# A change to a kernel

A Trainium2 kernel in raw Bass. Each change is traced through the code before it is run; then its result is given, and at the end why.

## The inputs

From the reference program:

~~~python
kernel_name = 'mk_vit_tower_d1_tok_img768_r4_4915f4'
~~~

The reference program's inputs, by name, type and shape:

~~~text
x: float32 [4, 3, 64, 64]
L0_tok_W0: float32 [64, 48]
L0_tok_b0: float32 [64]
L0_tok_W1: float32 [64, 192]
L0_tok_b1: float32 [64]
L0_tok_W2: float32 [64, 768]
L0_tok_b2: float32 [64]
L0_tok_Wf: float32 [192, 192]
L0_tok_bf: float32 [192]
L0_tok_idx0: int32 [4096]
L0_tok_idx1: int32 [1024]
L0_tok_idx2: int32 [256]
L0_attn_W_qkv: float32 [2304, 192]
L0_attn_W_out: float32 [192, 768]
L0_ffn_Wr: float32 [192, 8]
L0_ffn_w1: float32 [8, 192, 768]
L0_ffn_w3: float32 [8, 192, 768]
L0_ffn_w2: float32 [8, 768, 192]
L0_ffn_s1: float32 [192, 768]
L0_ffn_s3: float32 [192, 768]
L0_ffn_s2: float32 [768, 192]
~~~

## The kernel

This version passes the check below. Parts that the changes do not touch are left out, as marked.

~~~python
from contextlib import ExitStack
import numpy as np
import concourse.bass as bass
from concourse import mybir
ALU = mybir.AluOpType
ACT = mybir.ActivationFunctionType
AX = mybir.AxisListType
F32 = mybir.dt.float32
F32R = mybir.dt.float32r
I32 = mybir.dt.int32
P = 128
B = 4
CH = 3
GP = 16
EMB = 64
N1, C1 = 1024, 12
N2, C2 = 256, 48
X12 = 8 * B * C1 + 2 * B * C2
TOK = 256
N = B * TOK
NT = N // P
D = 192
KC = 2
TAIL = D - P
DW = P + 2 * TAIL
PLANES = 3
HEADS = 12
DH = 64
INNER = HEADS * DH
PAIRS = HEADS // 2
LOGIT_GAIN = 8.0
EXPERTS = 8
FF = 768
FM = FF // P
CAP = 320
CT = (P, P, CAP - 2 * P)
SLOTS = EXPERTS * CAP
DROPPED = 8192.0
SHARED_CHUNK = 512
RSQRT_START = float(0x5F3759DF)
RW = DW + 2
INIT_ROWS = 5
TRASH = N
LN_EPS = 1e-5
W13 = 2 * FF
def vit_tower(nc, ins, out):
    with ExitStack() as ctx:
        def sem(name):
            return ctx.enter_context(nc.semaphore(name))
        def sb(name, shape, dt=F32, where=ctx):
            return where.enter_context(nc.sbuf_tensor(name, shape, dt))
        slots_in = nc.dram_tensor("slots_in", [SLOTS, RW], F32, kind="Internal").ap()
        bank = ctx.enter_context(nc.psum_tensor("bank", [P, 8, 512], F32))
# ... lines 54 to 79 left out
        kz = sb("kz", [P, 2, 2, TOK], F32, early)
# ... lines 81 to 83 left out
        tok = ExitStack()
        idx0 = sb("idx0_s", [P, 2 * GP], I32, tok)
        idx12 = sb("idx12_s", [P, N1 + N2], I32, tok)
        patch_no = sb("patch_no", [P, 8 + 2], F32, tok)
# ... lines 88 to 91 left out
        x1p = sb("x1p", [B * C1, N1], F32, tok)
        g0 = sb("g0", [P, 2, GP, B * CH], F32, tok)
        s0 = sb("s0", [P, 2, B, GP * CH], F32, tok)
        s1g = sb("s1g", [P, B, 96], F32, tok)
        s2g = sb("s2g", [P, B, 96], F32, tok)
        w0t = sb("w0t", [GP * CH, EMB], F32, tok)
        w1t = sb("w1t", [96, 2, EMB], F32, tok)
        w2t = sb("w2t", [96, 8, EMB], F32, tok)
# ... lines 100 to 102 left out
        wft = sb("wft", [P, 2, D], F32, tok)
        x0t = sb("x0t", [GP * CH, 2, B, P], F32, tok)
        x1t = sb("x1t", [96, 2, B, 64], F32, tok)
        x2t = sb("x2t", [96, 8, B, 16], F32, tok)
# ... lines 107 to 111 left out
        xn = sb("xn", [P, 2, DW], F32, early)
        xt_hi = sb("xt_hi", [P, KC, TOK], F32R, early)
        xt_lo = sb("xt_lo", [P, KC, TOK], F32R, early)
        qt = sb("qt", [P, 2, TOK], F32, early)
        v = sb("v", [P, 2, INNER], F32, early)
        prob = sb("prob", [P, 2, 2, TOK], F32, early)
        prob_t = sb("prob_t", [P, 2, 2, TOK], F32, early)
        ot = sb("ot", [P, PAIRS, TOK], F32, early)
        early.close()
        late = ctx.enter_context(ExitStack())
# ... lines 122 to 149 left out
        idx12_in, x12_in = sem("idx12_in"), sem("x12_in")
        g0_in = [sem("g0_in_half0"), sem("g0_in_half1")]
        raw_in = [sem("raw_in_0"), sem("raw_in_1")]
        w2e_in = [sem("w2e_in_0"), sem("w2e_in_1")]
# ... lines 154 to 168 left out
        tok_copied = sem("tok_copied")
        fused = sem("fused")
        h_in = sem("h_in")
        wq_split = sem("wq_split")
        early_zeroed = sem("early_zeroed")
# ... lines 174 to 199 left out
        x2_hi_ready = sem("x2_hi_ready")
        x2_lo_ready = sem("x2_lo_ready")
        wr_split = sem("wr_split")
        logits_done = sem("logits_done")
        lsh_ready = sem("lsh_ready")
        ex_ready = sem("ex_ready")
        topk_ready = sem("topk_ready")
        late_zeroed = sem("late_zeroed")
        sct_done = sem("sct_done")
        sct_copied = sem("sct_copied")
        sc_lo_ready = sem("sc_lo_ready")
        rank_rows = sem("rank_rows")
        rank_read = sem("rank_read")
        slot_ready = sem("slot_ready")
        gu_done = sem("gu_done")
        gate_ready = sem("gate_ready")
        hid_ready = sem("hid_ready")
        xdt_done = sem("xdt_done")
        xd_hi_ready = sem("xd_hi_ready")
        xd_lo_ready = sem("xd_lo_ready")
        ye_done = sem("ye_done")
        ye_copied = sem("ye_copied")
        ys_done = sem("ys_done")
        ys_read = sem("ys_read")
        onehot = we[:].rearrange("p a c n -> p (a c n)")
        STEPS = ["t2", "o2", "i2_0", "i2_1", "t1", "o1", "t0_0", "a_0", "t0_1", "a_1"]
        STEP = {s: i + 1 for i, s in enumerate(STEPS)}
        NPRE = 6
        X2_BANK = (6, 7, 6, 1)
        MSTEPS = [(c, m) for c in range(N // SHARED_CHUNK) for m in range(FM)]
        GROUPS = [(k, g) for k in range(2) for g in range(NT // 4)]
        block = ctx.enter_context(nc.Block())
        @block.sync
        def _(sp):
            sp.dma_start(idx0[:], ins["idx0"]).then_inc(idx_in, 16)
            sp.dma_start(idx12[:], ins["idx12"].broadcast_to((P, N1 + N2))).then_inc(idx12_in, 16)
            sp.dma_start(patch_no[:], ins["patch_no"]).then_inc(idx12_in, 16)
            sp.dma_start(x12[:], ins["x12"]).then_inc(x12_in, 16)
            raw_qkv = raw[:].rearrange("p a c -> p (a c)")[:, 0:KC * 3 * INNER]
            for dst, src in ((ident, "ident"), (w2t, "w2t"), (w1t, "w1t"), (w0t, "w0t"), (i1m, "i1m"), (i2m, "i2m"),
                             (bcat, "bcat"), (wft, "wft"), (tri, "tri"), (iota8, "iota8"), (token_no, "token_no"),
                             (trash_no, "trash_no")):
                sp.dma_start(dst[:], ins[src]).then_inc(consts_in, 16)
            sp.dma_start(wr_raw[:], ins["wr"]).then_inc(wr_in, 16)
            sp.dma_start(raw_qkv, ins["wqkv"]).then_inc(wqkv_in, 16)
            sp.dma_start(wo[:], ins["wo"]).then_inc(wo_in, 16)
            sp.dma_start(w2s[:], ins["w2"][EXPERTS]).then_inc(w2s_in, 16)
            for e in range(2):
                sp.dma_start(w2e[:, e], ins["w2"][e]).then_inc(w2e_in[e], 16)
            sp.wait_ge(empty_ready, 2)
            rows = slots_in.rearrange("(q p r) d -> q p (r d)", p=P, r=INIT_ROWS)
            for q in range(SLOTS // (P * INIT_ROWS)):
                sp.dma_start(rows[q], empty[:].rearrange("p r d -> p (r d)")).then_inc(slots_empty, 16)
            sp.dma_start(out[TRASH:TRASH + CAP].rearrange("(p r) d -> p r d", r=INIT_ROWS),
                         empty[0:CAP // INIT_ROWS, :, 0:D]).then_inc(out_base, 16)
            sp.wait_ge(wq_split, 2)
            sp.dma_start(raw[:, 0], ins["w13"][EXPERTS]).then_inc(raw_in[0], 16)
            sp.dma_start(raw[:, 1], ins["w13"][0]).then_inc(raw_in[1], 16)
            sp.wait_ge(raw_split, 1)
            sp.dma_start(raw[:, 0], ins["w13"][1]).then_inc(raw_in[0], 16)
            sp.wait_ge(scattered, 16 * 2 * NT)
            def load_slots(e, par):
                full = slots_in[bass.ds(e * CAP, 2 * P), :].rearrange("(t p) d -> p t d", p=P)
                sp.dma_start(xd[:, par, 0:2, :], full).then_inc(xd_in[par], 16)
                sp.dma_start(xd[0:CT[2], par, 2, :], slots_in[bass.ds(e * CAP + 2 * P, CT[2]), :]).then_inc(xd_in[par], 16)
            def load_up(e, par):
                sp.wait_ge(raw_split, e + 2)
                sp.dma_start(raw[:, 1 - par], ins["w13"][bass.ds(e + 2, 1)].rearrange("o p c -> (o p) c")).then_inc(raw_in[1 - par], 16)
            def load_down(e, par):
                sp.wait_ge(ye_done, 3 * e + 3)
                sp.dma_start(w2e[:, par], ins["w2"][bass.ds(e + 2, 1)].rearrange("o p m d -> (o p) m d")).then_inc(w2e_in[par], 16)
            load_slots(0, 0)
            load_slots(1, 1)
            for t in range(NT):
# ... lines 274 to 291 left out
        def _(pool):
            nc.gpsimd.memset(empty[:], 0.0).then_inc(empty_ready, 1)
            pool.wait_ge(idx_in, 16)
            for half in range(2):
                for g in range(GP):
                    c = half * GP + g
                    nc.gpsimd.indirect_dma_start(out=g0[:, half, g, :], out_offset=None, in_=ins["x0"],
                                                 in_offset=bass.IndirectOffsetOnAxis(ap=idx0[:, c:c + 1], axis=0)).then_inc(g0_in[half], 16)
            def split(n, dst):
                src = raw[:, n % 2]
                pool.wait_ge(raw_in[n % 2], 16 * (n // 2 + 1))
                nc.gpsimd.tensor_scalar(dst[:, 0:2].rearrange("p c n -> p (c n)"), src, 1.0, 0.0, ALU.mult, ALU.add).then_inc(pool_hi, 1)
                pool.wait_ge(pool_hi, n + 1)
                nc.gpsimd.tensor_tensor(dst[:, 2], src[:, 0:W13], dst[:, 0].bitcast(F32), ALU.subtract).then_inc(pool_lo, 1)
                pool.wait_ge(pool_lo, n + 1)
                nc.gpsimd.tensor_tensor(dst[TAIL:P, 1], src[TAIL:P, W13:2 * W13], dst[TAIL:P, 1].bitcast(F32), ALU.subtract).then_inc(raw_split, 1)
                pool.wait_ge(raw_split, n + 1)
            pool.wait_ge(g0_in[0], 16 * GP)
            pool.wait_ge(g0_in[1], 16 * GP)
            split(0, ws[:])
            pool.wait_ge(picked, 3)
# ... lines 313 to 327 left out
            def add_rows(e, par, before=None):
                if before is not None:
                    pool.wait_ge(added[1 - par], before)
                for s, rows in enumerate(CT):
                    pool.wait_ge(ye_copied, 3 * e + s + 1)
                    pool.sem_inc(reg_waited, 1)
                    nc.gpsimd.indirect_dma_start(out=out, out_offset=bass.IndirectOffsetOnAxis(ap=wn[0:rows, par, s, 1:2].bitcast(I32), axis=0),
                                                 in_=ye[0:rows, par, s, :], in_offset=None,
                                                 compute_op=ALU.add).then_inc(added[par], 16)
            def next_hi(e, par, landed):
                pool.wait_ge(raw_in[1 - par], 16 * landed)
                pool.wait_ge(gu_done, len(MSTEPS) + FM * e + FM)
                pool.sem_inc(reg_waited, 1)
                nc.gpsimd.tensor_scalar(we[:, par, 0:2].rearrange("p c n -> p (c n)"), raw[:, 1 - par], 1.0, 0.0, ALU.mult, ALU.add).then_inc(pool_hi, 1)
# ... lines 342 to 355 left out
        def _(pe):
            mm = nc.tensor.matmul
            def product(dst, w, x_hi, x_lo):
                mm(dst, w[:, 2], x_hi[:, 0], start=True, stop=False)
                mm(dst, w[:, 0], x_lo[:, 0], start=False, stop=False)
                mm(dst, w[:, 1], x_lo[:, 1], start=False, stop=False)
                mm(dst, w[:, 1], x_hi[:, 1], start=False, stop=False)
                return mm(dst, w[:, 0], x_hi[:, 0], start=False, stop=True)
            def product_by_token(dst, x_hi, x_lo, w):
                mm(dst, x_hi[:, 0], w[:, 2], start=True, stop=False)
                mm(dst, x_lo[:, 0], w[:, 0], start=False, stop=False)
                mm(dst, x_lo[:, 1], w[:, 1], start=False, stop=False)
                mm(dst, x_hi[:, 1], w[:, 1], start=False, stop=False)
                return mm(dst, x_hi[:, 0], w[:, 0], start=False, stop=True)
            pe.wait_ge(x12_split, 2)
            pe.wait_ge(picks, 1)
            for q in range(2):
                for i, part in enumerate((x12_lo, x12_hi)):
                    for k in range(2):
                        at = 8 * B * C1 + (k * B + 2 * q) * C2
                        t = mm(bank[0:2 * C2, 6, q * N2:(q + 1) * N2], part[:, at:at + 2 * C2], onehot[:, 8 * N1 + k * N2:8 * N1 + (k + 1) * N2],
                               start=(i == 0 and k == 0), stop=(i == 1 and k == 1))
            t.then_inc(picked, 1)
# ... lines 379 to 390 left out
            for g in range(8):
                t = mm(bank[0:EMB, 2, 0:EMB], x2t[:, g].rearrange("p b t -> p (b t)"), w2t[:, g], start=(g == 0), stop=(g == 7))
            t.then_inc(pe_tok, 1)
            pe.wait_ge(tok_copied, STEP["o2"])
            for half in range(2):
                mm(bank[0:EMB, 6 + half, :], o2s[:], i2m[:, half], start=True, stop=True).then_inc(pe_tok, 1)
            pe.wait_ge(picks, 2)
            for half in range(2):
                for i, part in enumerate((x12_lo, x12_hi)):
                    for k in range(8):
                        t = mm(bank[0:B * C1, 4 + half, :], part[:, k * B * C1:(k + 1) * B * C1],
                               onehot[:, k * N1 + half * 512:k * N1 + (half + 1) * 512], start=(i == 0 and k == 0), stop=(i == 1 and k == 7))
                t.then_inc(picked, 1)
            for half in range(2):
                pe.wait_ge(picked_copied, 2 + half)
                for j in range(4 * half, 4 * half + 4):
                    t = nc.tensor.transpose(bank[:, 0, j * B * C1:(j + 1) * B * C1], x1p[:, j * P:(j + 1) * P], ident[0:B * C1, 0:B * C1])
            t.then_inc(turned, 1)
            pe.wait_ge(grouped, 2)
            for b in range(B):
                t = nc.tensor.transpose(bank[0:96, 1, b * P:(b + 1) * P], s1g[:, b], ident[:])
            t.then_inc(pe_tok, 1)
            pe.wait_ge(tok_copied, STEP["t1"])
            for q in range(2):
                for c in range(2):
                    t = mm(bank[:, 3, q * EMB:(q + 1) * EMB], x1t[:, c, 2 * q:2 * q + 2].rearrange("p b t -> p (b t)"), w1t[:, c],
                           start=(c == 0), stop=(c == 1))
            t.then_inc(pe_tok, 1)
            pe.wait_ge(tok_copied, STEP["o1"])
            for half in range(2):
                for q in range(2):
                    mm(bank[EMB:P, 4 + half, q * TOK:(q + 1) * TOK], o1s[:, q], i1m[:, half], start=True, stop=True)
            def turn_half(half):
                pe.wait_ge(grouped_0, half + 1)
                for b in range(B):
                    t = nc.tensor.transpose(bank[0:GP * CH, half, b * P:(b + 1) * P], s0[:, half, b], ident[:])
                t.then_inc(pe_tok, 1)
            def level_0(half):
                pe.wait_ge(tok_copied, STEP[f"t0_{half}"])
                mm(bank[0:EMB, 4 + half, :], w0t[:], x0t[:, half].rearrange("p b t -> p (b t)"),
                   start=True, stop=True).then_inc(pe_tok, 1)
            def fuse(half, b, done):
                dst = bank[:, (2, 6)[half] + b // 2, b % 2 * D:(b % 2 + 1) * D]
                mm(dst, cat_a[:, half, b], wft[:, 0], start=True, stop=False)
                t = mm(dst, cat_b[:, half, b], wft[0:EMB + 1, 1], start=False, stop=True)
                if done:
                    t.then_inc(fused, 1)
            turn_half(0)
            level_0(0)
            pe.wait_ge(tok_copied, STEP["a_0"])
            fuse(0, 0, False)
            fuse(0, 1, True)
            turn_half(1)
            fuse(0, 2, False)
            fuse(0, 3, True)
            level_0(1)
            pe.wait_ge(tok_copied, STEP["a_1"])
            fuse(1, 0, False)
            fuse(1, 1, True)
            fuse(1, 2, False)
            fuse(1, 3, True)
            def turn_x(b):
                pe.wait_ge(xn_ready, b + 1)
                for c in range(KC):
                    for half in range(2):
                        t = nc.tensor.transpose(bank[:, 6, c * TOK + half * P:c * TOK + (half + 1) * P],
                                                xn[:, half, c * P:(c + 1) * P], ident[:])
                t.then_inc(xt_done, 1)
            def project(col):
                product(bank[:, 4, 0:TOK], wq[:, :, col:col + P], xt_hi, xt_lo).then_inc(proj_done, 1)
            def project_q(b, p, first=False):
                if not first:
                    pe.wait_ge(k_ready, PAIRS * b + p)
                if p == 0:
                    pe.wait_ge(xt_lo_ready, b + 1)
                project(p * P)
            def project_k(b, p):
                pe.wait_ge(q_ready, PAIRS * b + p + 1)
                project(INNER + p * P)
            def project_v(side, sh, bk):
                cols = slice(2 * INNER + side * (INNER // 2), 2 * INNER + (side + 1) * (INNER // 2))
                rows = slice(sh * P, (sh + 1) * P)
                product_by_token(bank[:, bk, 0:INNER // 2], xt_hi[:, :, rows], xt_lo[:, :, rows], wq[:, :, cols]).then_inc(vproj_done, 1)
            def scores(b, hd):
                u = HEADS * b + hd
                if hd % 2 == 0:
                    pe.wait_ge(q_ready, PAIRS * b + hd // 2 + 1)
                    pe.wait_ge(k_ready, PAIRS * b + hd // 2 + 1)
                if hd >= 2:
                    pe.wait_ge(exp_done, u - 1)
                for half in range(2):
                    t = mm(bank[:, hd % 2, half * TOK:(half + 1) * TOK], qt[:, hd // 2 % 2, half * P:(half + 1) * P],
                           kz[:, hd // 2 % 2, hd % 2], start=True, stop=True)
                t.then_inc(scores_done, 1)
            def turn_probs(b, hd):
                u = HEADS * b + hd
                pe.wait_ge(norm_done, u + 1)
                if hd >= 2:
                    pe.wait_ge(pt_ready, u - 1)
                for sh in range(2):
                    for half in range(2):
                        t = nc.tensor.transpose(bank[:, 2 + hd % 2, sh * TOK + half * P:sh * TOK + (half + 1) * P],
                                                prob[:, hd % 2, half, sh * P:(sh + 1) * P], ident[:])
                t.then_inc(pt_done, 1)
            def values(b, hd):
                u = HEADS * b + hd
                pe.wait_ge(pt_ready, u + 1)
                if hd == 0:
                    pe.wait_ge(v_ready, 4 * b + 2)
                if hd == HEADS // 2:
                    pe.wait_ge(v_ready, 4 * b + 4)
                if hd % 2 == 0 and hd:
                    pe.wait_ge(o_ready, PAIRS * b + hd // 2)
                rows = slice(hd % 2 * DH, (hd % 2 + 1) * DH)
                for sh in range(2):
                    t = mm(bank[rows, 5, 0:TOK], v[:, sh, hd * DH:(hd + 1) * DH], prob_t[:, hd % 2, sh],
                           start=(sh == 0), stop=(sh == 1))
                t.then_inc(pv_done, 1)
            def project_out(b, half, bk):
                pe.wait_ge(o_ready, PAIRS * b + PAIRS)
                for p in range(PAIRS):
                    t = mm(bank[:, bk, 0:D], ot[:, p, half * P:(half + 1) * P], wo[:, p], start=(p == 0), stop=(p == PAIRS - 1))
                t.then_inc(oproj_done, 1)
            turn_x(0)
            pe.wait_ge(wq_split, 2)
            pe.wait_ge(early_zeroed, 1)
            project_q(0, 0, first=True)
            project_v(0, 0, 7)
            project_k(0, 0)
            pe.wait_ge(xt_lo_ready, 1)
            project_v(0, 1, 6)
            project_q(0, 1)
            pe.wait_ge(wo_in, 16)
            project_k(0, 1)
            scores(0, 0)
            def image(b, last):
                for hd in range(HEADS):
                    if hd < HEADS - 1:
                        scores(b, hd + 1)
                    elif not last:
                        scores(b + 1, 0)
                    if hd < HEADS - 4:
                        (project_k if hd % 2 else project_q)(b, hd // 2 + 2)
                    elif not last:
                        (project_k if hd % 2 else project_q)(b + 1, hd // 2 - 4)
                    elif hd > HEADS - 4:
                        turn_x2(hd - (HEADS - 3))
                    if hd == 3:
                        project_v(1, 1, 7)
                    if hd == 7 and not last:
                        pe.wait_ge(v_ready, 4 * b + 4)
                        turn_x(b + 1)
                    turn_probs(b, hd)
                    if hd == 1:
                        pe.wait_ge(v_ready, 4 * b + 2)
# ... lines 546 to 559 left out
            def turn_x2(q):
                pe.wait_ge(xn2_ready, 2 * q + 2)
                if q == 0:
                    pe.wait_ge(v_ready, 4 * B)
                if q == 2:
                    pe.wait_ge(x2_lo_ready, 1)
                for c in range(KC):
                    for i in range(2):
                        t = nc.tensor.transpose(bank[:, X2_BANK[q], c * TOK + i * P:c * TOK + (i + 1) * P],
                                                xs[:, 0, 2 * q + i, c * P:(c + 1) * P], ident[:])
                t.then_inc(x2t_done, 1)
            with pe.Fori(0, B - 1) as b:
                image(b, False)
            image(B - 1, True)
            def logits(tiles):
                for t in tiles:
                    rows = slice(t * P, (t + 1) * P)
                    x = product_by_token(bank[:, 0, t * EXPERTS:(t + 1) * EXPERTS], x2_hi[:, :, rows], x2_lo[:, :, rows], wr)
                return x
            def hidden(n, weights, m, x_hi, x_lo, cols, w):
                pair = 4 + 2 * (m % 2)
                if not (isinstance(n, int) and n < 2):
                    pe.wait_ge(hid_ready, n - 1)
                for half in range(2):
                    at = half * FF + m * P
                    t = product(bank[:, pair + half, 0:w], weights[:, :, at:at + P], x_hi[:, :, cols], x_lo[:, :, cols])
                t.then_inc(gu_done, 1)
            def shared_hidden(n):
                c, m = MSTEPS[n]
                hidden(n, ws, m, x2_hi, x2_lo, slice(c * SHARED_CHUNK, (c + 1) * SHARED_CHUNK), SHARED_CHUNK)
            pe.wait_ge(raw_split, 1)
            pe.wait_ge(wr_split, 2)
# ... lines 592 to 613 left out
            for i in range(2 * NT):
# ... lines 615 to 620 left out
                for half in range(2):
                    dst = bank[:, b0 + half, :]
                    cols = slice(half * 512, (half + 1) * 512)
                    mm(dst, oh_t[:, k, t * P:(t + 1) * P], sc_lo[:, cols], start=True, stop=False)
                    x = mm(dst, oh_t[:, k, t * P:(t + 1) * P], sc_hi[:, cols], start=False, stop=True)
                x.then_inc(rank_rows, 1)
                if i % 2 == 1 and n < len(MSTEPS):
# ... lines 628 to 635 left out
            for t in range(NT):
                if t >= 4:
                    pe.wait_ge(ys_read, t - 3)
                for m in range(FM):
                    x = mm(bank[:, t % 4, 0:D], hs[:, m, t * P:(t + 1) * P], w2s[:, m], start=(m == 0), stop=(m == FM - 1))
                x.then_inc(ys_done, 1)
            def turn_slots(e, par, first=False):
                if first:
                    pe.wait_ge(ys_read, NT)
                else:
                    pe.wait_ge(xd_lo_ready, e)
                pe.wait_ge(xd_in[par], 32 * (e // 2 + 1) if isinstance(e, int) else 32 * (e_pair[0] + 1))
                for c in range(KC):
                    for s, rows in enumerate(CT):
                        t = nc.tensor.transpose(bank[:, c, s * P:s * P + rows], xd[0:rows, par, s, c * P:(c + 1) * P],
                                                ident[0:rows, 0:rows])
                t.then_inc(xdt_done, 1)
            e_pair = [0]
            def expert(e, par, last):
                pe.wait_ge(xd_lo_ready, e + 1)
                pe.wait_ge(raw_split, e + 2)
                for m in range(FM):
                    hidden(len(MSTEPS) + FM * e + m, we[:, par], m, xd_hi, xd_lo, slice(0, CAP), CAP)
                if not last:
                    if par == 1:
# ... lines 661 to 663 left out
                pe.wait_ge(hid_ready, len(MSTEPS) + FM * e + FM)
                for s, rows in enumerate(CT):
                    if not (isinstance(e, int) and 3 * e + s < 2):
                        pe.wait_ge(ye_copied, 3 * e + s - 1)
                    for m in range(FM):
                        t = mm(bank[0:rows, 2 + (3 * par + s) % 2, 0:D], he[:, m, s * P:s * P + rows], w2e[:, par, m],
                               start=(m == 0), stop=(m == FM - 1))
                    t.then_inc(ye_done, 1)
            turn_slots(0, 0, first=True)
            e_pair_now = [0]
            expert(0, 0, False)
# ... lines 675 to 681 left out
            expert(EXPERTS - 2, 0, False)
            expert(EXPERTS - 1, 1, True)
        @block.scalar
        def _(sc):
            fn = nc.scalar.activation
            def copied(step, *ops):
                sc.wait_ge(pe_tok, STEP[step])
                for x in ops:
                    last = x()
                last.then_inc(tok_copied, 1)
            def grouped_rows(dst, src, g):
                return fn(dst.rearrange("p b (g c) -> p g b c", g=g), src.rearrange("p (g b c) -> p g b c", g=g, b=dst.shape[1]), ACT.Copy)
            sc.wait_ge(picked, 1)
            fn(x2p[:].rearrange("p q n -> p (q n)"), bank[0:2 * C2, 6, :], ACT.Copy).then_inc(picked_copied, 1)
            sc.wait_ge(turned, 1)
            for q in range(2):
                x = grouped_rows(s2g[:, 2 * q:2 * q + 2], bank[:, 7, q * 4 * C2:(q + 1) * 4 * C2], 2)
            x.then_inc(grouped, 1)
            copied("t2", lambda: fn(x2t[:].rearrange("p g b t -> p b g t"), bank[0:96, 0, :].rearrange("p (b g t) -> p b g t", b=B, g=8), ACT.Copy))
            copied("o2", lambda: fn(o2s[:], bank[0:EMB, 2, 0:EMB], ACT.Copy))
            sc.wait_ge(consts_in, 16 * 12)
            for half in range(2):
                copied(f"i2_{half}", lambda: fn(cat_b[0:EMB, half].rearrange("p b t -> p (b t)"), bank[0:EMB, 6 + half, :],
                                                ACT.Identity, bias=bcat[0:EMB, 1:2]))
            for half in range(2):
                sc.wait_ge(picked, 2 + half)
                fn(x1p[:, half * 512:(half + 1) * 512], bank[0:B * C1, 4 + half, :], ACT.Copy).then_inc(picked_copied, 1)
            sc.wait_ge(turned, 2)
            grouped_rows(s1g[:], bank[:, 0, 0:8 * B * C1], 8).then_inc(grouped, 1)
            copied("t1", lambda: fn(x1t[:].rearrange("p c b t -> p b c t"), bank[0:96, 1, :].rearrange("p (b c t) -> p b c t", b=B, c=2), ACT.Copy))
            copied("o1", lambda: fn(o1s[:].rearrange("p q e -> p (q e)"), bank[:, 3, 0:2 * EMB], ACT.Copy))
            def copy_half(half):
                copied(f"t0_{half}", lambda: fn(x0t[:, half].rearrange("p b t -> p (b t)"), bank[0:GP * CH, half, :], ACT.Copy))
            def copy_level_0(half):
                copied(f"a_{half}", lambda: fn(cat_a[:, half].rearrange("p b t -> p (b t)"), bank[:, 4 + half, :],
                                               ACT.Identity, bias=bcat[:, 0:1]))
            def copy_h(half, q):
                sc.wait_ge(fused, 2 * half + q + 1)
                fn(h[:].rearrange("p (b i) d -> p i b d", i=2)[:, half, 2 * q:2 * q + 2],
                   bank[:, (2, 6)[half] + q, 0:2 * D].rearrange("p (b d) -> p b d", b=2), ACT.Copy).then_inc(h_in, 1)
            copy_half(0)
            copy_level_0(0)
            copy_h(0, 0)
            copy_half(1)
            copy_h(0, 1)
            copy_level_0(1)
            copy_h(1, 0)
            copy_h(1, 1)
            def copy_x(b):
                sc.wait_ge(xt_done, b + 1)
                fn(xt_hi[:].rearrange("p c t -> p (c t)"), bank[:, 6, :], ACT.Copy).then_inc(xt_hi_ready, 1)
            def copy_q(b, p):
                sc.wait_ge(proj_done, HEADS * b + 2 * p + 1)
                fn(qt[:, p % 2], bank[:, 4, 0:TOK], ACT.Copy, scale=LOGIT_GAIN).then_inc(q_ready, 1)
            def copy_v(n, side, sh, bk):
                sc.wait_ge(vproj_done, n)
                fn(v[:, sh, side * (INNER // 2):(side + 1) * (INNER // 2)], bank[:, bk, 0:INNER // 2], ACT.Copy).then_inc(v_ready, 1)
            def exps(b, hd):
                sc.wait_ge(max_ready, HEADS * b + hd + 1)
                for half in range(2):
                    last = fn(prob[:, hd % 2, half], bank[:, hd % 2, half * TOK:(half + 1) * TOK], ACT.Exp,
                              bias=negmax[:, hd % 2, half:half + 1], accum_out=rowsum[:, hd % 2, half:half + 1])
                last.then_inc(exp_done, 1)
            def copy_probs(b, hd):
                u = HEADS * b + hd
                sc.wait_ge(pt_done, u + 1)
                if hd >= 2:
                    sc.wait_ge(pv_done, u - 1)
                fn(prob_t[:, hd % 2].rearrange("p s t -> p (s t)"), bank[:, 2 + hd % 2, :], ACT.Copy).then_inc(pt_ready, 1)
            def copy_o(b, p):
                sc.wait_ge(pv_done, HEADS * b + 2 * p + 2)
                fn(ot[:, p], bank[:, 5, 0:TOK], ACT.Copy).then_inc(o_ready, 1)
            copy_x(0)
            copy_q(0, 0)
            copy_v(1, 0, 0, 7)
# ... lines 757 to 787 left out
            def copy_x2(q):
                sc.wait_ge(x2t_done, q + 1)
                fn(x2_hi[:, :, q * TOK:(q + 1) * TOK], bank[:, X2_BANK[q], :].rearrange("p (c t) -> p c t", c=KC), ACT.Copy).then_inc(x2_hi_ready, 1)
            with sc.Fori(0, B - 1) as b:
                image(b, False)
            image(B - 1, True)
            def silu(n, m, w):
                sc.wait_ge(gu_done, n + 1)
                if not (isinstance(n, int) and n < 2):
                    sc.wait_ge(hid_ready, n - 1)
                fn(gate[:, m % 2, 0:w], bank[:, 4 + 2 * (m % 2), 0:w], ACT.Silu).then_inc(gate_ready, 1)
            for n in range(NPRE):
                silu(n, MSTEPS[n][1], SHARED_CHUNK)
                if n == 1:
                    copy_x2(3)
                    sc.wait_ge(xn2_ready, NT)
                    fn(xs[:, 1, :, 0:DW], xs[:, 0, :, 0:DW], ACT.Copy).then_inc(xs1_ready, 1)
                if n == 2:
                    sc.wait_ge(lsh_ready, 1)
                    fn(big[1][:], big[0][:], ACT.Exp).then_inc(ex_ready, 1)
            sc.wait_ge(late_zeroed, 3)
            sc.wait_ge(sct_done, 1)
            fn(sc_hi[0:EXPERTS], bank[0:EXPERTS, 0:2, :].rearrange("p a c -> p (a c)"), ACT.Copy).then_inc(sct_copied, 1)
            sc.wait_ge(sct_done, 2)
            fn(oh_t[0:EXPERTS, 0], bank[0:EXPERTS, 2:4, :].rearrange("p a c -> p (a c)"), ACT.Copy).then_inc(sct_copied, 1)
            sc.wait_ge(sct_done, 3)
            fn(oh_t[0:EXPERTS, 1], bank[0:EXPERTS, 0:2, :].rearrange("p a c -> p (a c)"), ACT.Copy).then_inc(sct_copied, 1)
            for n in range(NPRE, len(MSTEPS)):
                silu(n, MSTEPS[n][1], SHARED_CHUNK)
            def split_slots(e):
                sc.wait_ge(xdt_done, e + 1)
                fn(xd_hi[:], bank[:, 0:KC, 0:CAP], ACT.Copy).then_inc(xd_hi_ready, 1)
            def copy_out(e, par, stored=None):
                if stored is not None:
                    sc.wait_ge(added[par], stored)
                for s, rows in enumerate(CT):
                    sc.wait_ge(ye_done, 3 * e + s + 1)
                    fn(ye[0:rows, par, s], bank[0:rows, 2 + (3 * par + s) % 2, 0:D], ACT.Copy,
                       scale=wn[0:rows, par, s, 0:1]).then_inc(ye_copied, 1)
            def expert(e, par, last, stored=None):
                for m in range(FM):
                    silu(len(MSTEPS) + FM * e + m, m, CAP)
                if not last:
                    split_slots(e + 1)
                copy_out(e, par, stored)
# ... lines 833 to 838 left out
            expert(EXPERTS - 2, 0, False, 48 * (EXPERTS // 2 - 1))
            expert(EXPERTS - 1, 1, True, 48 * (EXPERTS // 2 - 1))
        @block.vector
        def _(vec):
# ... lines 843 to 845 left out
            def step(x):
                x.then_inc(dve, 1)
                steps[0] += 1
                vec.wait_ge(dve, offset[0] + steps[0])
# ... lines 850 to 860 left out
            nc.vector.memset(cat_b[EMB:EMB + 1].rearrange("p h b t -> p (h b t)"), 1.0)
            nc.vector.memset(kz[:].rearrange("p a b t -> p (a b t)"), 0.0).then_inc(early_zeroed, 1)
            def split_lo(src, dst, cols, signal):
                tt(dst[:, 2, cols], src[:, 0, cols], dst[:, 0, cols].bitcast(F32), ALU.subtract)
                tt(dst[TAIL:P, 1, cols], src[TAIL:P, 1, cols], dst[TAIL:P, 1, cols].bitcast(F32), ALU.subtract).then_inc(signal, 1)
            vec.wait_ge(wr_in, 16)
            nc.vector.tensor_copy(wr[:, 0:KC], wr_raw[:]).then_inc(wr_split, 1)
            vec.wait_ge(wr_split, 1)
            split_lo(wr_raw, wr, slice(0, EXPERTS), wr_split)
            vec.wait_ge(empty_ready, 1)
            vec.wait_ge(consts_in, 16 * 12)
# ... lines 872 to 875 left out
            vec.wait_ge(wq_split, 1)
            split_lo(raw_qkv, wq, slice(0, 3 * INNER), wq_split)
            def regroup(half):
                vec.wait_ge(g0_in[half], 16 * GP)
                nc.vector.tensor_copy(s0[:, half].rearrange("p b (g c) -> p b g c", g=GP),
                                      g0[:, half].rearrange("p g (b c) -> p b g c", b=B)).then_inc(grouped_0, 1)
            def inv_std_steps(m, a, n):
                cols = slice(a, a + n)
                var, y, t, half_v = ve[:, cols], rstd[:, cols], nt1[:, cols], hv[:, cols]
                yield ts(var, m[:, cols, 1], LN_EPS, None, ALU.add)
                yield ts(y.bitcast(I32), var.bitcast(I32), 1, None, ALU.arith_shift_right)
                yield ts(y.bitcast(I32), y.bitcast(I32), -1.0, RSQRT_START, ALU.mult, ALU.add)
                yield ts(half_v, var, -0.5, None, ALU.mult)
                for _ in range(3):
                    yield tt(t, y, y, ALU.mult)
                    yield tt(t, t, half_v, ALU.mult)
                    yield stt(y, t, 1.5, y, ALU.add, ALU.mult)
            def inv_std(m, a, n):
                for x in inv_std_steps(m, a, n):
                    step(x)
            def half_moments(half, images):
                for b in images:
                    c = half * B + b
                    step(nc.vector.bn_stats(stats[:, c], h[:, 2 * b + half]))
                    step(nc.vector.bn_aggr(mv[:, c], stats[:, c]))
            regroup(0)
            regroup(1)
            for q in range(2):
                vec.wait_ge(h_in, q + 1)
                half_moments(0, (2 * q, 2 * q + 1))
            inv_std(mv, 0, B)
            vec.wait_ge(h_in, 3)
            half_moments(1, (0,))
            inv_std(mv, B, 1)
            def normalize(b):
                for half in range(2):
                    t = 2 * b + half
                    m = mv[:, bass.ds(half * B + b, 1), 0]
                    r = rstd[:, bass.ds(half * B + b, 1)]
                    for to, cols in ((slice(0, D), slice(0, D)), (slice(D, DW), slice(P, D))):
                        x = ts(xn[:, half, to], h[:, bass.ds(t, 1), cols].rearrange("p o d -> p (o d)"), m, r, ALU.subtract, ALU.mult)
                x.then_inc(xn_ready, 1)
            def rest_x(b):
                vec.wait_ge(xt_hi_ready, b + 1)
                tt(xt_lo[:].rearrange("p c t -> p (c t)"), bank[:, 6, :], xt_hi[:].rearrange("p c t -> p (c t)").bitcast(F32),
                   ALU.subtract).then_inc(xt_lo_ready, 1)
            def copy_k(b, p):
                vec.wait_ge(proj_done, HEADS * b + 2 * p + 2)
                nc.vector.tensor_copy(kz[0:DH, p % 2, 0], bank[0:DH, 4, 0:TOK])
                nc.vector.tensor_copy(kz[DH:P, p % 2, 1], bank[DH:P, 4, 0:TOK]).then_inc(k_ready, 1)
            def head_max(b, hd):
                vec.wait_ge(scores_done, HEADS * b + hd + 1)
                nc.vector.tensor_reduce(negmax[:, hd % 2], bank[:, hd % 2, :].rearrange("p (h s) -> p h s", h=2), AX.X, ALU.max,
                                        negate=True).then_inc(max_ready, 1)
            def head_norm(b, hd):
                vec.wait_ge(exp_done, HEADS * b + hd + 1)
                step(nc.vector.reciprocal(rinv[:, hd % 2], rowsum[:, hd % 2]))
                for half in range(2):
                    x = ts(prob[:, hd % 2, half], prob[:, hd % 2, half], rinv[:, hd % 2, half:half + 1], None, ALU.mult)
                x.then_inc(norm_done, 1)
            normalize(0)
            rest_x(0)
            half_moments(1, (1,))
            copy_k(0, 0)
            vec.wait_ge(h_in, 4)
            half_moments(1, (2, 3))
            inv_std(mv, B + 1, B - 1)
            copy_k(0, 1)
            head_max(0, 0)
            head_norm(0, 0)
            def earlier_moments():
                for t in range(NT - 2):
                    yield nc.vector.bn_aggr(mv2[:, t], stats2[:, t])
                yield from inv_std_steps(mv2, 0, NT - 2)
            def image(b, last):
                moments = earlier_moments()
                for hd in range(HEADS):
                    if hd < HEADS - 1:
                        head_max(b, hd + 1)
                    elif not last:
                        head_max(b + 1, 0)
                    if hd in (1, 3, 5, 7):
                        copy_k(b, hd // 2 + 2)
                    if hd == 9 and not last:
                        copy_k(b + 1, 0)
                    if hd < HEADS - 1:
                        head_norm(b, hd + 1)
                    elif not last:
                        head_norm(b + 1, 0)
                        copy_k(b + 1, 1)
                    if hd == 5 and not last:
                        vec.wait_ge(xt_done, b + 1)
# ... lines 968 to 987 left out
            def normalize_2(t):
                ts(xs[:, 0, t, 0:D], h[:, t], mv2[:, t, 0:1], rstd[:, t:t + 1], ALU.subtract, ALU.mult)
                ts(xs[:, 0, t, D:DW], h[:, t, P:D], mv2[:, t, 0:1], rstd[:, t:t + 1], ALU.subtract, ALU.mult).then_inc(xn2_ready, 1)
            def rest_x2(q):
                vec.wait_ge(x2_hi_ready, q + 1)
                cols = slice(q * TOK, (q + 1) * TOK)
                tt(x2_lo[:, :, cols], bank[:, X2_BANK[q], :].rearrange("p (c t) -> p c t", c=KC), x2_hi[:, :, cols].bitcast(F32),
                   ALU.subtract).then_inc(x2_lo_ready, 1)
# ... lines 996 to 1001 left out
            offset[0] = per_image * (B - 2)
            image(B - 1, True)
            for t in (NT - 2, NT - 1):
                step(nc.vector.bn_aggr(mv2[:, t], stats2[:, t]))
# ... lines 1006 to 1008 left out
            def wide(x):
                return x.unsqueeze(2).to_broadcast([P, NT, EXPERTS])
            def mul_hidden(n, m, dst, w):
                vec.wait_ge(gate_ready, n + 1)
                tt(dst, gate[:, m % 2, 0:w], bank[:, 5 + 2 * (m % 2), 0:w], ALU.mult).then_inc(hid_ready, 1)
            done = [0]
            def shared_mul():
                n = done[0]
                if n < len(MSTEPS):
                    c, m = MSTEPS[n]
                    mul_hidden(n, m, hs[:, m, c * SHARED_CHUNK:(c + 1) * SHARED_CHUNK], SHARED_CHUNK)
                    done[0] += 1
# ... lines 1021 to 1038 left out
            def choose(k, vals, top, idx):
                step(nc.vector.tensor_reduce(top, vals, AX.X, ALU.max))
                step(tt(key, vals, wide(top), ALU.is_lt))
                step(stt(key, key, float(EXPERTS), iota8[:], ALU.mult, ALU.add))
                step(nc.vector.tensor_reduce(idx, key, AX.X, ALU.min))
                step(tt(oh[:, k], iota8[:], wide(idx), ALU.is_equal))
# ... lines 1045 to 1068 left out
            for i in range(2 * NT):
                k, t = divmod(i, NT)
                b0 = 2 - 2 * (i % 2)
                rows = bank[:, b0:b0 + 2, :].rearrange("p a c -> p (a c)")
                own = xs[:, k, t, DW:DW + 1]
                vec.wait_ge(rank_rows, i + 1)
# ... lines 1075 to 1077 left out
                if t:
                    ts(junk[:, 0:t * P], rows[:, 0:t * P], own, None, ALU.is_ge, ALU.add, rk[:, k, t, 0:1])
                ts(junk[:, t * P:N], rows[:, t * P:N], own, None, ALU.is_gt, ALU.add, rk[:, k, t, 1:2])
                stt(junk[:, N:N + P], rows[:, t * P:(t + 1) * P], own, tri[:], ALU.is_equal, ALU.mult,
                    accum_out=rk[:, k, t, 2:3]).then_inc(rank_read, 1)
                if i % 2 == 1:
# ... lines 1084 to 1099 left out
            def rest_slots(e, par, added_before=None):
                vec.wait_ge(xd_hi_ready, e + 1)
                if added_before is not None:
                    vec.wait_ge(added[par], added_before)
                nc.vector.tensor_copy(wn[:, par, 0:2], xd[:, par, 0:2, DW:RW])
                nc.vector.tensor_copy(wn[0:CT[2], par, 2], xd[0:CT[2], par, 2, DW:RW])
                tt(xd_lo[:], bank[:, 0:KC, 0:CAP], xd_hi[:].bitcast(F32), ALU.subtract).then_inc(xd_lo_ready, 1)
            def next_lo(e, par, m):
                w = W13 // (FM // 2)
                cols = slice(m // 2 * w, (m // 2 + 1) * w)
                src, dst = raw[:, par].rearrange("p (c n) -> p c n", c=KC), we[:, 1 - par]
                if m == 0:
                    vec.wait_ge(pool_hi, e + 3)
                if m % 2 == 0:
                    tt(dst[:, 2, cols], src[:, 0, cols], dst[:, 0, cols].bitcast(F32), ALU.subtract)
                else:
                    x = tt(dst[TAIL:P, 1, cols], src[TAIL:P, 1, cols], dst[TAIL:P, 1, cols].bitcast(F32), ALU.subtract)
                    if m == FM - 1:
                        x.then_inc(raw_split, 1)
            def expert(e, par, added_before=None, splits=True):
                if not (isinstance(e, int) and e == 0):
                    vec.wait_ge(ye_done, 3 * e)
                for m in range(FM):
                    mul_hidden(len(MSTEPS) + FM * e + m, m, he[:, m], CAP)
                    if splits:
                        next_lo(e, par, m)
                if not (isinstance(e, int) and e == EXPERTS - 1):
                    rest_slots(e + 1, 1 - par, added_before)
# ... lines 1128 to 1135 left out
def _interp(n_in, n_out):
    pos = (np.arange(n_out, dtype=np.float32) + np.float32(0.5)) * np.float32(n_in / n_out) - np.float32(0.5)
    pos = np.clip(pos, 0.0, n_in - 1).astype(np.float32)
    i0 = np.floor(pos).astype(np.int64)
    i1 = np.minimum(i0 + 1, n_in - 1)
    w = (pos - i0).astype(np.float32)
    m = np.zeros((n_in, n_out), np.float32)
    m[i0, np.arange(n_out)] += np.float32(1.0) - w
    m[i1, np.arange(n_out)] += w
    return m
def _layout(x, W0, b0, W1, b1, W2, b2, Wf, bf, idx0, idx1, idx2, Wqkv, Wout, Wr, w1, w3, w2, s1, s3, s2):
    def patches(p):
        n = 64 // p
        return x.reshape(B, CH, n, p, n, p).transpose(2, 4, 0, 3, 5, 1).reshape(n * n, B * p * p * CH)
# ... lines 1150 to 1154 left out
    place = np.arange(P, dtype=np.float32)[:, None]
# ... lines 1156 to 1176 left out
    rows = np.arange(P * INIT_ROWS).reshape(P, INIT_ROWS)
# ... lines 1178 to 1182 left out
    def chunks(w):
        tail = np.concatenate([w[..., P:, :], w[..., P:, :]], -2)
        return np.stack([w[..., 0:P, :], tail], -2)
# ... lines 1186 to 1193 left out
def kernel(x, L0_tok_W0, L0_tok_b0, L0_tok_W1, L0_tok_b1, L0_tok_W2, L0_tok_b2, L0_tok_Wf, L0_tok_bf,
# ... lines 1195 to 1203 left out
    ins = {k: nc.dram_tensor(f"in_{k}", a.shape, mybir.dt.from_np(a.dtype), kind="ExternalInput").ap() for k, a in arrays.items()}
    out = nc.dram_tensor("out_tokens", (N + CAP, D), F32, kind="ExternalOutput").ap()
# ... lines 1206 to 1209 left out
~~~

## The check

Each version is built for the chip and then run in the instruction-level simulator with its race detector on. The run must end, and the outputs must be finite and agree with the reference within bounds. A version can fail by a data race, a semaphore race, a deadlock, NaN or inf, wrong values, a read of memory that it has not written, or a refusal by the build. The simulator fills memory that was never written with NaN and refuses most reads of bytes that still belong to an earlier tile.

## Change 1, to the kernel above

~~~diff
--- before.py
+++ after.py
@@ -243,6 +243,7 @@
             sp.dma_start(wr_raw[:], ins["wr"]).then_inc(wr_in, 16)
             sp.dma_start(raw_qkv, ins["wqkv"]).then_inc(wqkv_in, 16)
             sp.dma_start(wo[:], ins["wo"]).then_inc(wo_in, 16)
+            sp.wait_ge(g0_in[1], 16 * GP)
             sp.dma_start(w2s[:], ins["w2"][EXPERTS]).then_inc(w2s_in, 16)
             for e in range(2):
                 sp.dma_start(w2e[:, e], ins["w2"][e]).then_inc(w2e_in[e], 16)
@@ -445,7 +446,7 @@
             fuse(0, 3, True)
             level_0(1)
             pe.wait_ge(tok_copied, STEP["a_1"])
-            fuse(1, 0, False)
+            fuse(1, 0, True)
             fuse(1, 1, True)
             fuse(1, 2, False)
             fuse(1, 3, True)
@@ -478,9 +479,10 @@
                     pe.wait_ge(k_ready, PAIRS * b + hd // 2 + 1)
                 if hd >= 2:
                     pe.wait_ge(exp_done, u - 1)
+                rows = slice(hd % 2 * DH, (hd % 2 + 1) * DH)
                 for half in range(2):
-                    t = mm(bank[:, hd % 2, half * TOK:(half + 1) * TOK], qt[:, hd // 2 % 2, half * P:(half + 1) * P],
-                           kz[:, hd // 2 % 2, hd % 2], start=True, stop=True)
+                    t = mm(bank[:, hd % 2, half * TOK:(half + 1) * TOK], qt[rows, hd // 2 % 2, half * P:(half + 1) * P],
+                           kz[rows, hd // 2 % 2, hd % 2], start=True, stop=True)
                 t.then_inc(scores_done, 1)
             def turn_probs(b, hd):
                 u = HEADS * b + hd
@@ -715,18 +717,19 @@
             def copy_level_0(half):
                 copied(f"a_{half}", lambda: fn(cat_a[:, half].rearrange("p b t -> p (b t)"), bank[:, 4 + half, :],
                                                ACT.Identity, bias=bcat[:, 0:1]))
-            def copy_h(half, q):
-                sc.wait_ge(fused, 2 * half + q + 1)
-                fn(h[:].rearrange("p (b i) d -> p i b d", i=2)[:, half, 2 * q:2 * q + 2],
-                   bank[:, (2, 6)[half] + q, 0:2 * D].rearrange("p (b d) -> p b d", b=2), ACT.Copy).then_inc(h_in, 1)
+            def copy_h(n, half, b, images):
+                sc.wait_ge(fused, n)
+                fn(h[:].rearrange("p (b i) d -> p i b d", i=2)[:, half, b:b + images],
+                   bank[:, (2, 6)[half] + b // 2, b % 2 * D:(b % 2 + images) * D].rearrange("p (b d) -> p b d", b=images), ACT.Copy).then_inc(h_in, 1)
             copy_half(0)
             copy_level_0(0)
-            copy_h(0, 0)
+            copy_h(1, 0, 0, 2)
             copy_half(1)
-            copy_h(0, 1)
+            copy_h(2, 0, 2, 2)
             copy_level_0(1)
-            copy_h(1, 0)
-            copy_h(1, 1)
+            copy_h(3, 1, 0, 1)
+            copy_h(4, 1, 1, 1)
+            copy_h(5, 1, 2, 2)
             def copy_x(b):
                 sc.wait_ge(xt_done, b + 1)
                 fn(xt_hi[:].rearrange("p c t -> p (c t)"), bank[:, 6, :], ACT.Copy).then_inc(xt_hi_ready, 1)
@@ -935,9 +938,10 @@
                 x.then_inc(norm_done, 1)
             normalize(0)
             rest_x(0)
+            vec.wait_ge(h_in, 4)
             half_moments(1, (1,))
             copy_k(0, 0)
-            vec.wait_ge(h_in, 4)
+            vec.wait_ge(h_in, 5)
             half_moments(1, (2, 3))
             inv_std(mv, B + 1, B - 1)
             copy_k(0, 1)
~~~

### Trace

1. The diff, hunk by hunk.
 - SP queue: a new `sp.wait_ge(g0_in[1], 16 * GP)` before the `w2s` and `w2e` loads.
 - PE: `fuse(1, 0, ...)` now increments `fused`. It writes bank 6.
 - PE: `scores` contracts over 64 partitions of `qt` and `kz` instead of 128, into banks 0 and 1.
 - ACT: `copy_h` takes `(n, half, b, images)`. Five calls replace four, touching `fused`, `h_in`, `h` and banks 2, 3, 6 and 7.
 - DVE: a new `wait_ge(h_in, 4)` before `half_moments(1, (1,))`, and the later wait becomes 5.

2. SP wait. Can it hang? `g0_in[1]` gets 16 increments of 16 from the Pool gathers, which is 256 = `16 * GP`. Pool needs only its own memset and `idx_in` for them, and `idx_in` comes from the first SP DMA. Every constant load, `x12` and `wqkv` stand above the new wait. The wait equals the full count, so it is met only when all gathers have landed. The loads below it are merely later, and their semaphores keep their totals. No cycle arises.

3. `scores`, values. For hd = 0, rows are 0:64, and `kz[0:64, 0, 0]` is what `copy_k` writes with `kz[0:DH, p % 2, 0]`. For hd = 1, rows are 64:128, and `kz[DH:P, p % 2, 1]` is written. The omitted halves hold only the zeros of the `kz` memset, so each dropped product is zero. hd = 11 uses slot 5 % 2 = 1, rows 64:128, the same way. Both operands start at partition 0 or at 64, which are legal row tile positions.

4. `scores`, row tiles. The Trainium skill's PSUM page warns that TensorE writes from different row tiles into one bank collide. Even heads use rows 0:64 and bank 0, and odd heads use rows 64:128 and bank 1. Adjacent matmuls on different row tiles therefore land in different banks. Reuse of bank `hd % 2` waits for `exp_done` at u - 1. This hunk holds.

5. Counts of `fused`. The calls with done=True are (0,1) → 1, (0,3) → 2, (1,0) → 3, (1,1) → 4 and (1,3) → 5. ACT waits 1, 2, 3, 4, 5 for its five copies. n = 3 reads image 0 of half 1, n = 4 reads image 1, and n = 5 reads images 2 and 3. Each requested product is complete when its count arrives.

6. Copy shapes. `copy_h(3, 1, 0, 1)` reads `bank[:, 6, 0:192]` into `h` images 0:1. `copy_h(4, 1, 1, 1)` reads `bank[:, 6, 192:384]` into images 1:2. `copy_h(5, 1, 2, 2)` reads `bank[:, 7, 0:384]` into images 2:4. Source and destination shapes are [128, 1, 192] or [128, 2, 192]. All are inside the bank, and the ACT reads of PSUM are legal.

7. `h_in` at DVE. The printed increments reach 5. Wait 1 covers (half 0, images 0,1), and wait 2 covers images 2,3. Wait 3 covers (half 1, image 0), used by `half_moments(1, (0,))` and `normalize(0)`, which read `h` tiles 0 and 1. Wait 4 precedes image 1, and wait 5 precedes images 2 and 3. The data reads of `h` are covered.

8. Bank 6 between PE and ACT during the fusion. After `fuse(1, 0, True)` makes `fused` 3, ACT may start `copy_h(3, 1, 0, 1)`, a read of bank 6 over 128 partitions. PE's next instructions are `fuse(1, 1, True)`, whose `dst` is `bank[:, 6 + 1 // 2, 192:384]`, again bank 6. Does PE wait in between? The printed lines hold no wait between the two `fuse` calls. ACT waits only for 3, not 4. Columns are disjoint, yet bank and quadrants match. The PSUM page states that two engines on one bank × quadrant collide even at disjoint columns, and asks for a guard by bank. Before the change, ACT read bank 6 only after `fused` 3 meant both images, while PE moved on to bank 7. That separation is gone.

9. The next user of bank 6. `turn_x(0)` waits `xn_ready` ≥ 1, then transposes into `bank[:, 6, 0:512]`. `xn_ready` comes from `normalize(0)`, which follows `vec.wait_ge(h_in, 3)`. Before the change `h_in` 3 meant that the read of `bank[:, 6, 0:384]` had completed. Now it means only that columns 0:192 were read. `copy_h(4, 1, 1, 1)` reads columns 192:384 and raises `h_in` to 4. Does anything make PE wait for 4? The added `vec.wait_ge(h_in, 4)` stands after `normalize(0)` and `rest_x(0)`, so it is behind the `xn_ready` increment. PE's earlier `fused` increments say nothing of ACT's progress. The transpose for c = 0, half = 1 writes columns 128:256 and the c = 1 ones write 256:512, so the very same bytes overlap a read that nothing orders.

10. Bank 7. `project_v(0, 0, 7)` comes after `project_q(0, 0, first=True)`, which waits `xt_lo_ready` ≥ 1. That needs `xt_hi_ready` from `copy_x(0)`, which is behind `copy_h(5, ...)` in ACT's strict FIFO. Bank 7 stays ordered.

11. Deadlock check of the new DVE wait. `h_in` 4 needs `fused` 4, which PE raises before `turn_x(0)`. `h_in` 5 needs `fused` 5, likewise before. `rest_x(0)` before the wait already depends on `copy_x(0)`, which ACT reaches only after its five copies. Both waits are therefore met on arrival.

12. Weighing. Steps 2 to 7, 10 and 11 leave no hang or wrong index. Two unordered pairs remain, both on bank 6. The first met is ACT's read of image 0 against PE's `fuse(1, 1)` write of the same bank, possible the moment `fused` reaches 3. The second is ACT's read of columns 192:384 against the transposes of `turn_x(0)`, a byte overlap. The race detector should report one of these before any value comparison. The left-out parts of `image` and `expert` come after this point and do not bear on it. The forecast is a data race with a PSUM bank conflict.

Verdict before the run: it fails with a data race (chance of passing: 4 in 100).

### Result

The version failed with a data race.

~~~text
PsumBankConflict: PSUM bank conflict (core 0): Activation READ(bank) and the earlier PE WRITE(bank) both use PSUM bank 6, partitions 0-31, and nothing orders them: the earlier instruction is PE instruction #100 and engine Activation is only synchronized with PE instructions through #98.
Prior Instruction I-664 :  PE Matmult out=[dt.float32@bank_set+3264:[[4096, 128], [1, 192]]] in=[dt.float32@wft_set+192:[[384, 65], [1, 192]], dt.float32@cat_b_set+640:[[1024, 65], [1, 128]]] start_tensor_calc=False stop_tensor_calc=True tile_size=(128, 128) tile_position=(0, 0)  update:S[fused]++1
Current Instruction I-2343 : ACT Activation wait:S[fused]>=3 out=[dt.float32@h_set+192:[[1536, 128], [1, 192]]] in=[dt.float32@bank_set+3072:[[4096, 128], [1, 192]], 0, 1, 0] func=ActivationFunctionType.Copy  update:S[h_in]++1
~~~

## Trying a fix

Step 8 found it: I-664 is `fuse(1, 1, True)` at 3264 = 6·512 + 192, I-2343 `copy_h(3, 1, 0, 1)` at 3072, with PE known only through #98. Image 1 needs a free bank; 5 also clears step 9's overlap, which a wait between the fuses would leave.

~~~diff
--- before.py
+++ after.py
@@ -432,5 +432,5 @@
                    start=True, stop=True).then_inc(pe_tok, 1)
             def fuse(half, b, done):
-                dst = bank[:, (2, 6)[half] + b // 2, b % 2 * D:(b % 2 + 1) * D]
+                dst = bank[:, ((2, 2, 3, 3), (6, 5, 7, 7))[half][b], b % 2 * D:(b % 2 + 1) * D]
                 mm(dst, cat_a[:, half, b], wft[:, 0], start=True, stop=False)
                 t = mm(dst, cat_b[:, half, b], wft[0:EMB + 1, 1], start=False, stop=True)
@@ -721,5 +721,5 @@
                 sc.wait_ge(fused, n)
                 fn(h[:].rearrange("p (b i) d -> p i b d", i=2)[:, half, b:b + images],
-                   bank[:, (2, 6)[half] + b // 2, b % 2 * D:(b % 2 + images) * D].rearrange("p (b d) -> p b d", b=images), ACT.Copy).then_inc(h_in, 1)
+                   bank[:, ((2, 2, 3, 3), (6, 5, 7, 7))[half][b], b % 2 * D:(b % 2 + images) * D].rearrange("p (b d) -> p b d", b=images), ACT.Copy).then_inc(h_in, 1)
             copy_half(0)
             copy_level_0(0)
~~~

Bank 6 now holds only image 0, whose copy raises `h_in` to 3 before `turn_x(0)` can start. PE enters bank 5 after `tok_copied` reaches `STEP["a_1"]`, and `values(0, 0)` reuses it after `pt_ready`, behind `copy_h(4, 1, 1, 1)` in ACT order. Counts stay at 5. The remaining risk is a fault hidden behind the first one, in the 64-row `scores` or beside a left-out line that touches these banks; it looks small. Chance of passing: 86 in 100.

The patched version passed the check.

The run confirms that the pair no longer meets in bank 6 and that no other fault shows in the simulator; the patched version was not run on a chip. The patch cures the fault by placement and adds no wait. It keeps all five copies and gives up only the shared bank for images 0 and 1, using bank 5 as well. The `scores`, SP and DVE hunks passed together with it, so none is proven alone.

## Why change 1 failed

The rule that decides the case is in the message and on the Trainium skill's PSUM page: accesses by two engines to one bank and quadrant must be ordered, disjoint columns or not. In the earlier passing kernel that order came from the count: `fused` 3 was raised only after both images of bank 6, and PE then moved on to bank 7.

A chip is exposed too: per that page an overlap in time raises `PSUM_COLLISION` and can give wrong reads.

The trace in hindsight. Step 8 decided it, and it holds.

Step 4 is too wide in one sentence: `scores` waits for `exp_done` only when `hd >= 2`. For the first two heads of a later image, the order comes from `turn_probs` of heads 10 and 11 of the image before, which waits for `norm_done`. Its conclusion stands. In step 2, the full count is that of the 16 gathers of half 1, since `g0_in[0]` counts the others; nothing there turns on it. Recounted: `fused` and `h_in` both reach 5 in the printed lines, the gathers give 16·16 = 256, and hd = 11 uses slot 1.

Step 9's second fault, `turn_x(0)` against `copy_h(4, 1, 1, 1)`, follows from the code, but no run shows it. The patched version lacks it, because that copy reads bank 5 there. It passed with the `scores` row slices, the SP wait and the DVE waits unchanged, which agrees with steps 2 to 4 and 11 in the simulator.

To carry over. When a completion signal is split so that a reader may start earlier, check whether the producer's next writes go to the same PSUM bank and quadrants, and whether later users of that bank relied on a count that now means less.
